# A change to a kernel

A Trainium2 kernel in raw Bass. Each change is traced through the code before it is run; then its result is given, and at the end why.

## The inputs

From the reference program:

~~~python
kernel_name = 'mk_perceiver_d1_seqx_r8_c9bd00'
~~~

The reference program's inputs, by name, type and shape:

~~~text
x: float32 [16, 32, 512]
ctx_4096: float32 [16, 512, 512]
L0_xattn_Wq: float32 [512, 512]
L0_xattn_Wk: float32 [512, 128]
L0_xattn_Wv: float32 [512, 128]
L0_xattn_Wo: float32 [512, 512]
L0_attn_Wq: float32 [512, 512]
L0_attn_Wk: float32 [512, 128]
L0_attn_Wv: float32 [512, 128]
L0_attn_Wo: float32 [512, 512]
L0_ffn_weight_q3: int8 [8192, 12]
L0_ffn_weight_norm: float32 [8192, 1]
L0_ffn_bias: float32 [512]
~~~

## The kernel

This version passes the check below. Parts that the changes do not touch are left out, as marked.

~~~python
from contextlib import ExitStack
import numpy as np
import concourse.bass as bass
from concourse import mybir
from concourse.alu_op_type import AluOpType as ALU
F32 = mybir.dt.float32
F32R = mybir.dt.float32r
BF16 = mybir.dt.bfloat16
I32 = mybir.dt.int32
U8 = mybir.dt.uint8
ACT = mybir.ActivationFunctionType
AX = mybir.AxisListType.X
P = 128
B, S, D, KEYS = 16, 32, 512, 512
HEADS, G, HD = 32, 8, 16
R = HEADS // G
KV = G * HD
C = D // P
KT = KEYS // P
TOK = B * S
TILES = TOK // P
BPT = P // S
GS = 32
SCALE = float(HD) ** -0.5
EPS = 1e-5
MASKED = -1e30
NGRP = D * TILES // GS
NTRIP = NGRP * GS // 8
CHUNKED = ("residual1", "queries", "keys_values")
STEPS = [(step, c) for step in ("residual1", "normalise1", "transpose1", "queries", "keys_values", "heads_to_columns",
# ... lines 31 to 37 stand in the diff
         (15, 5): [(9, 0), (10, 0), (11, 0), (12, 0)], (15, 7): [(4, 1)], (16, 0): [(13, 0), (5, 1)],
         (16, 2): [(6, 1), (7, 1)], (16, 3): [(8, 1)], (16, 5): [(9, 1), (10, 1), (11, 1)],
         (16, 7): [(12, 1), (13, 1)], (17, 1): [(0, 2), (1, 2)], (17, 2): [(2, 2), (3, 2), (14, 0)],
         (17, 4): [(4, 2), (14, 1)], (17, 7): [(5, 2)]}
LATE = [(0, 3), (1, 3), (2, 3), (3, 3), (6, 2), (7, 2), (8, 2), (4, 3), (9, 2), (10, 2), (5, 3), (11, 2), (12, 2),
# ... lines 43 to 46 left out
K_PART = (0, 0, 0, 1, 1, 2)
Q_PART = (0, 1, 2, 0, 1, 0)
SLOTS = len(K_PART)
STACK = SLOTS * HD
HALF = G // 2
MROWS = 3 * HALF
ROWS = STACK + MROWS
VW = HD + 1
TILE = 32
def constants():
    inv = (1.0 / np.float32(10000.0) ** (np.arange(0, HD, 2, dtype=np.float32)[: HD // 2] / np.float32(HD))).astype(np.float32)
# ... lines 58 to 64 left out
    group_of_row = (np.arange(P)[:, None] // HD == np.arange(G)[None, :]).astype(np.float32)
# ... lines 66 to 72 left out
def perceiver(nc, x_d, ctx_d, xwq_d, xwk_d, xwv_d, xwo_d, swq_d, swk_d, swv_d, swo_d, q3_d, norm_d, bias_d,
              rope_d, causal_d, group_mask_d, batch_mask_d, sel_d, ident_d, out_d):
    xf = x_d.rearrange("b s d -> (b s) d").rearrange("(t p) d -> p t d", p=P)
    of = out_d.rearrange("b s d -> (b s) d").rearrange("(t p) d -> t p d", p=P)
    with ExitStack() as ctx:
# ... lines 78 to 83 left out
        rope = sb("rope_sb", [P, 2, HD])
# ... lines 85 to 87 left out
        bias = sb("bias_sb", [P, D])
# ... lines 89 to 91 left out
        swq_h, swq_l, wT_h, wT_l = (sb(name, [P, C, D], F32R) for name in ("swq_h", "swq_l", "wT_h", "wT_l"))
        cx = sb("cx", [P, 2, KT, D])
# ... lines 94 to 98 left out
        vaug = sb("vaug", [P, 4, KT, G, VW])
        kstack = sb("kstack", [P, 4, G, KEYS], BF16)
        qstack = sb("qstack", [P, G, 4, P], BF16)
# ... lines 102 to 105 left out
        mparts = mwide[:, :, STACK:ROWS].rearrange("p h (k j) -> p h k j", k=3)
        rden = sb("rden", [P, 2, G])
        o_raw = sb("o_raw", [P, 2, P])
        o_sb = sb("o_sb", [P, 2, G, HD])
        oT = sb("oT", [P, TILES, R, P])
        xs = sb("xs", [P, TILES, D])
# ... lines 112 to 114 left out
        q3 = sb("q3_sb", [P, TILES, D // GS * 3], I32)
        wnorm = sb("wnorm", [P, 2, NGRP])
# ... lines 117 to 124 left out
        xwq, xhT, xh, qparts, wnat = carve((2048, 2048, 2048, 3072, 2048))
        pT = region[:, 0:G * KT * P].rearrange("p (g a n) -> p g a n", g=G, a=KT)
# ... lines 127 to 129 left out
        qparts = qparts.bitcast(BF16).rearrange("p (k b r t) -> p k b r t", k=3, b=B, r=R)
        swkv, swo = region[:, 4096:5120], region[:, 5120:7168]
        swkv = swkv.rearrange("p (i c n) -> p i c n", i=2, c=C)
        swo = swo.rearrange("p (r n) -> p r n", r=R)
# ... lines 134 to 138 left out
        old_cx = cx[:].rearrange("p i a d -> p (i a d)")
        old_raw = wkv_raw[:].rearrange("p i c n -> p (i c n)")
        old_kstack = kstack[:].rearrange("p i g n -> p (i g n)").bitcast(F32)
        xnT_h, xnT_l = cT_h, cT_l
        wo = old_cx[:, 0:2048].rearrange("p (r n) -> p r n", r=R)
        swq = old_cx[:, 2048:4096].rearrange("p (c n) -> p c n", c=C)
        q_rot = by_tile(old_cx[:, 2048:4096])
        o2T = q_rot.rearrange("p t (r b n) -> p t r b n", r=R, b=BPT)
# ... lines 147 to 152 left out
        q2T = by_tile(qstack[:].rearrange("p g i n -> p (g i n)").bitcast(F32)).rearrange("p t (b n) -> p t b n", b=BPT)
# ... lines 154 to 156 left out
        scratch = kstack[:, 2:4].rearrange("p a g n -> p (a g n)").bitcast(F32)
        qbytes = scratch[:, 0:3 * NTRIP].bitcast(I32).rearrange("p (n k) -> p n k", k=3)
        qvals = scratch[:, 3 * NTRIP:11 * NTRIP].bitcast(I32).rearrange("p (n k) -> p n k", k=8)
        wq_dg = qstack[:].rearrange("p g i n -> p (g i n)").bitcast(F32).rearrange("p (c r n) -> p c r n", c=C, r=R)
        bits = scratch[:, 11 * NTRIP:15 * NTRIP].bitcast(I32).rearrange("p (k n) -> p k n", k=4)
# ... lines 162 to 170 left out
        b_y = (b_x, b_s)
        b_tx = (b_t, b_x)
        o_rows = b_d[:, 2 * P:4 * P]
        o_cols = b_d[:, 2 * P:3 * P]
# ... lines 175 to 182 stand in the diff
            wq_ordered zeros_ready mwide_ready unpack_step unpacked w_scaled w_step w_ready w_transposed wT_high wT_ready swq_high swq_ready swkv_high swkv_ready pv_zero weights_loaded swkv_loaded swq_loaded tail_weights_loaded
            wo_summed x1_ready xn_transposed xnT_high xnT_ready
            sq_summed sq_turned q_rot_ready skv_summed sk_turned v2_ready k_rot_ready q_transposed q2T_ready spread_ready
            v_spread vbd_ready k_transposed k2T_ready kbd_ready ss_summed smax_ready ss_shifted p2_ready ssum_ready rsum_ready
# ... lines 187 to 194 stand in the diff
         wq_ordered, zeros_ready, mwide_ready, unpack_step, unpacked, w_scaled, w_step, w_ready, w_transposed, wT_high, wT_ready, swq_high, swq_ready, swkv_high, swkv_ready, pv_zero, weights_loaded, swkv_loaded, swq_loaded, tail_weights_loaded,
         wo_summed, x1_ready, xn_transposed, xnT_high, xnT_ready,
         sq_summed, sq_turned, q_rot_ready, skv_summed, sk_turned, v2_ready, k_rot_ready, q_transposed, q2T_ready, spread_ready,
         v_spread, vbd_ready, k_transposed, k2T_ready, kbd_ready, ss_summed, smax_ready, ss_shifted, p2_ready, ssum_ready, rsum_ready,
         p2_scaled, p_transposed, pT2_ready, so_summed, o2T_ready, swo_summed, x2_ready, xn2_transposed, xnT2_high, xnT2_ready, x2b_ready,
# ... lines 200 to 202 left out
        ctx_loaded = [sem(f"ctx_loaded{i}") for i in range(2)]
        kstack_loaded = [sem(f"kstack_loaded{i}") for i in range(4)]
        qstack_loaded = [sem(f"qstack_loaded{i}") for i in range(4)]
        LAST, TRIPS = B + 1, 3
        def slots(eng, slot, start, trips=TRIPS):
            for n in range(start):
                slot(n, 0)
            with eng.Fori(0, trips) as trip:
                for n in range(start, start + 4):
                    slot(n, trip)
            for n in range(start + 4 * trips, LAST + 1):
                slot(n, 0)
        def looped(trip):
            return not isinstance(trip, int)
        def live(m, trip):
            return looped(trip) or 0 <= m < B
        def wait(eng, semaphore, per, m, extra, trip):
            base = per * m + extra
            if looped(trip):
                assert base >= 0
                eng.wait_ge(semaphore, 4 * per * trip + base)
            elif base > 0:
                eng.wait_ge(semaphore, base)
        def wait_ring(eng, semaphores, m, trip, dmas=1):
            ring = len(semaphores)
            base = 16 * dmas * (m // ring + 1)
            if looped(trip):
                eng.wait_ge(semaphores[m % ring], 16 * dmas * (4 // ring) * trip + base)
            elif m >= 0:
                eng.wait_ge(semaphores[m % ring], base)
        def splits_keys(n, g, trip):
            return g == 1 and (looped(trip) or 1 <= n < B - 1)
        def wait_queries(eng, m, trip):
            if looped(trip):
# ... lines 237 to 244 stand in the diff
            return C - 1 if (n, g) == (B - 1, 0) else None
        def count(eng, semaphore, value):
            if value > 0:
                eng.wait_ge(semaphore, value)
        def take(number, t, steps):
# ... lines 250 to 252 left out
            elif (step, "chunks") in steps:
                steps[step, "chunks"](t, c)
            elif c == C - 1:
# ... lines 256 to 264 left out
        def _(sp):
            def load_ctx(m, trip):
                sp.dma_start(cx[:, m % 2], ctx_d[4 * trip + m].rearrange("(p a) d -> p a d", a=KT)).then_inc(ctx_loaded[m % 2], 16)
            def stack_keys(m, part):
                for s in range(SLOTS):
                    if K_PART[s] == part:
                        sp.dma_start(kstack[HD * s:HD * s + HD, m % 4], kparts[:, m % 2, part]).then_inc(kstack_loaded[m % 4], 16)
            def stack_queries(m, trip):
                for s in range(SLOTS):
# ... lines 274 to 283 stand in the diff
                load_ctx(1, 0)
                sp.wait_ge(ctx_transposed, C)
                load_ctx(2, 0)
# ... lines 287 to 301 stand in the diff
                m = n + 1
                if looped(trip):
                    passed, transposed, split = (
                        sp.snap(step * trip + base) for step, base in
                        ((4 * G, max(1, G * (n - 1))), (4 * C, C * m + C), (4, m + 1)))
                else:
                    passed, transposed, split = G * (n - 1), C * m + C, m + 1
                if live(n + 3, trip):
                    sp.wait_ge(ctx_transposed, transposed)
                    load_ctx(n + 3, trip)
                if live(m, trip):
                    if not looped(trip) and m == 2:
# ... lines 314 to 320 stand in the diff
                if live(n + 2, trip) and (looped(trip) or n >= 2):
                    sp.wait_ge(st_ready, passed)
                    stack_queries(n + 2, trip)
            def load_weights(n):
                if n == B - 4:
                    for dst, src in ((rope, rope_d), (causal.bitcast(I32), causal_d), (group_mask, group_mask_d), (batch_mask, batch_mask_d)):
                        sp.dma_start(dst[:], src).then_inc(consts_loaded, 16)
                    sp.dma_start(bias[:], bias_d.partition_broadcast(P)).then_inc(consts_loaded, 16)
                if n == B - 3:
                    for i, w in enumerate((swk_d, swv_d)):
                        sp.dma_start(swkv[:, i], w.rearrange("(c p) n -> p c n", p=P)).then_inc(swkv_loaded, 16)
                    sp.wait_ge(ctx_transposed, C * (B - 1))
                    for g in range(G):
                        sp.dma_start(wo[HD * g:HD * g + HD],
                                     xwo_d[R * HD * g:R * HD * (g + 1)].rearrange("(r d) n -> d r n", r=R)).then_inc(weights_loaded, 16)
# ... lines 336 to 341 stand in the diff
                                     swo_d[R * HD * g:R * HD * (g + 1)].rearrange("(r d) n -> d r n", r=R)).then_inc(tail_weights_loaded, 16)
            opening()
            slots(sp, slot, 2, trips=2)
            for t in range(TILES):
                sp.wait_ge(out_ready, t + 1)
                sp.dma_start(of[t], xn[:, t]).then_inc(out_stored, 16)
            sp.wait_ge(out_stored, 16 * TILES)
        @block.gpsimd
        def _(pool):
            nc.gpsimd.memset(vaug[:, :, :, :, HD:VW], 1.0).then_inc(ones_ready, 1)
# ... lines 352 to 355 left out
            def key_parts(m, trip):
                wait(pool, k_res, 1, m, 1, trip)
                wait_ring(pool, kstack_loaded, m - 2, trip, SLOTS)
                nc.gpsimd.tensor_tensor(kparts[:, m % 2, 1], kres[:], zeros[:], ALU.add).then_inc(k_mid, 1)
                wait(pool, k_mid, 1, m, 1, trip)
                nc.gpsimd.tensor_tensor(kparts[:, m % 2, 2], kres[:], kparts[:, m % 2, 1], ALU.subtract).then_inc(k_low, 1)
            def max_parts(m, half, trip):
# ... lines 363 to 367 left out
                nc.gpsimd.tensor_tensor(maxres[:, half], nm, mparts[:, half, 0], ALU.subtract).then_inc(mpart_res, 1)
# ... lines 369 to 371 left out
                nc.gpsimd.tensor_tensor(mparts[:, half, 2], maxres[:, half], mparts[:, half, 1], ALU.subtract).then_inc(mpart_ready, 1)
            def slot(n, trip):
                if live(n - 1, trip):
                    max_parts(n - 1, 1, trip)
                if splits_keys(n, 1, trip):
# ... lines 377 to 388 stand in the diff
                pool.wait_ge(sq_turned, t + 1)
                nc.gpsimd.tensor_tensor(q_rot[:, t], q_rot[:, t], rotq_b[:, t % 2], ALU.add).then_inc(q_rot_ready, 1)
            def keys_values(t):
                if t == 0:
                    pool.wait_ge(k_low, B)
                    nc.gpsimd.tensor_copy(spread, ident[:].rearrange("p (b k) -> p b k", b=BPT).unsqueeze(2).to_broadcast([P, BPT, HALF, S])
                                          ).then_inc(spread_ready, 1)
                    pool.wait_ge(consts_loaded, 80)
                pool.wait_ge(sk_turned, t + 1)
                nc.gpsimd.tensor_tensor(k_rot[:, t], k_rot[:, t], rotk_b[:, t], ALU.add).then_inc(k_rot_ready, 1)
            def heads_to_columns(t):
                pool.wait_ge(k2T_ready, t + 1)
                nc.gpsimd.tensor_tensor(kbd[:, t], k2T[:, t].rearrange("p (b k) -> p b k", b=BPT).unsqueeze(2).to_broadcast([P, BPT, G, S]),
                                        group_mask[:].unsqueeze(1).unsqueeze(3).to_broadcast([P, BPT, G, S]), ALU.mult).then_inc(kbd_ready, 1)
            def probabilities(t):
                pool.wait_ge(rsum_ready, t + 1)
                nc.gpsimd.tensor_tensor(p2[:, t], p2[:, t], ssum[:, t].unsqueeze(3).to_broadcast([P, BPT, G, S]), ALU.mult).then_inc(p2_scaled, 1)
# ... lines 406 to 412 left out
            wide = wnat.rearrange("p (n k) -> p n k", k=GS)
            def opening():
                pool.wait_ge(wv_high, 1)
                nc.gpsimd.tensor_tensor(wkv_l[:, 1], wkv_raw[:, 1], wkv_h[:, 1].bitcast(F32), ALU.subtract).then_inc(wv_split, 1)
                pool.wait_ge(xwq_loaded, 16)
                for c in (2, 3):
                    nc.gpsimd.tensor_copy(wq_dg[:, c].rearrange("p r (d g) -> p r d g", g=G),
                                          xwq[:, c].rearrange("p (g r d) -> p r d g", g=G, r=R)).then_inc(wq_ordered, 1)
                key_parts(0, 0)
                pool.wait_ge(packed_loaded, 32)
                nc.gpsimd.tensor_copy(qbytes.rearrange("p n k -> p (n k)"),
# ... lines 424 to 438 stand in the diff
                wait(act, k_summed, 1, m, 1, trip)
                wait_ring(act, kstack_loaded, m - 2, trip, SLOTS)
                nc.scalar.activation(kparts[:, m % 2, 0], b_k[:], ACT.Copy).then_inc(k_high, 1)
            def max_rows(m, half, trip):
# ... lines 443 to 445 left out
                nc.scalar.activation(qstack[STACK:ROWS, HALF * half:HALF * half + HALF, m % 4],
                                     m_rows[STACK:ROWS].unsqueeze(1).to_broadcast([MROWS, HALF, P]),
                                     ACT.Copy).then_inc(mrows_ready, 1)
            def slot(n, trip):
                for g in range(G):
                    if splits_keys(n, g, trip):
                        key_high(n + 1, trip)
                    if g == 6 and live(n - 2, trip):
# ... lines 454 to 456 left out
                        nc.scalar.activation(oT[:, tile, :, S * (m % BPT):S * (m % BPT) + S],
                                             o_cols.rearrange("p (r t) -> p r t", r=R), ACT.Copy).then_inc(oT_ready, 1)
                    if g % 2 == 0 and live(n + 2, trip):
                        m, c = n + 2, g // 2
                        wait(act, ctx_transposed, C, m, c + 1, trip)
                        wait(act, v_chunk, C, m - 1, c + 1, trip)
                        nc.scalar.activation(cT_h[:, c], b_tx[c % 2][:], ACT.Copy).then_inc(ctx_high, 1)
# ... lines 464 to 474 left out
                    if g == 3 and live(n + 1, trip):
                        m = n + 1
                        wait(act, v_chunk, C, m, C, trip)
# ... lines 478 to 481 left out
                    if live(n - 1, trip):
# ... lines 483 to 485 left out
                        nc.scalar.activation(pT[:, g], b_c[g % 2][:].rearrange("p (a n) -> p a n", a=KT),
# ... lines 487 to 496 left out
            def split_weights(piece):
                if piece == 0:
                    act.wait_ge(v_chunk, C * B)
# ... lines 500 to 506 left out
            def heads_to_columns(t):
                act.wait_ge(q_transposed, t + 1)
                nc.scalar.activation(q2T[:, t].rearrange("p b (r t) -> p r b t", r=R),
                                     bank_x[t][:].rearrange("p (r b t) -> p r b t", r=R, b=BPT), ACT.Copy).then_inc(q2T_ready, 1)
# ... lines 511 to 522 left out
            def attend(t):
                act.wait_ge(so_summed, t + 1)
                nc.scalar.activation(o2T[:, t].rearrange("p r b t -> p b r t"),
                                     bank_x[t][:].rearrange("p (b r t) -> p b r t", b=BPT, r=R), ACT.Copy).then_inc(o2T_ready, 1)
# ... lines 527 to 531 left out
            def context(m, c):
                act.wait_ge(ctx_transposed, C * m + c + 1)
                count(act, v_chunk, C * (m - 1) + c + 1)
                nc.scalar.activation(cT_h[:, c], (b_first[c] if m == 0 else b_tx[c % 2])[:], ACT.Copy).then_inc(ctx_high, 1)
            def query_high(r):
                act.wait_ge(q_summed, r + 1)
                nc.scalar.activation(qparts[:, 0, :, r], b_c[r % 2][:].rearrange("p (b t) -> p b t", t=S), ACT.Copy).then_inc(q_high, 1)
            def query_mid(r):
                act.wait_ge(q_res, r + 1)
                nc.scalar.activation(qparts[:, 1, :, r], xh[:, r].rearrange("p (b t) -> p b t", t=S), ACT.Copy).then_inc(q_mid, 1)
            def opening():
                act.wait_ge(wk_loaded, 16)
                nc.scalar.activation(wkv_h[:, 0].rearrange("p c (d g) -> p c d g", g=G),
                                     wkv_raw[:, 0].rearrange("p c (g d) -> p c d g", g=G), ACT.Copy).then_inc(wk_high, 1)
                context(0, 0)
                context(0, 1)
                act.wait_ge(wv_loaded, 16)
                nc.scalar.activation(wkv_h[:, 1], wkv_raw[:, 1], ACT.Copy).then_inc(wv_high, 1)
                context(0, 2)
                context(0, 3)
                act.wait_ge(ident_loaded, 16)
                nc.scalar.activation(ident_h[:], ident[:], ACT.Copy).then_inc(identh_ready, 1)
# ... lines 554 to 556 left out
                act.wait_ge(xwq_loaded, 16)
                nc.scalar.activation(wq_dg[:, 0].rearrange("p r (d g) -> p r d g", g=G),
                                     xwq[:, 0].rearrange("p (g r d) -> p r d g", g=G, r=R), ACT.Copy).then_inc(wq_ordered, 1)
                act.wait_ge(v_chunk, C)
# ... lines 561 to 568 left out
                context(1, 2)
                query_mid(0)
                query_high(1)
                context(1, 3)
                query_mid(1)
# ... lines 574 to 579 stand in the diff
            late(steps)
        @block.vector
        def _(dve):
            nc.vector.memset(b_d[:], 0.0).then_inc(pv_zero, 1)
            def normalise(m, trip):
                acc = o_rows.rearrange("p (g v) -> p g v", v=TILE)
                wait(dve, oraw_transposed, 1, m, 1, trip)
                nc.vector.reciprocal(rden[:, m % 2], acc[:, :, HD]).then_inc(rden_ready, 1)
                wait(dve, rden_ready, 1, m, 1, trip)
                nc.vector.tensor_tensor(o_sb[:, m % 2], acc[:, :, 0:HD],
                                        rden[:, m % 2].unsqueeze(2).to_broadcast([P, G, HD]), ALU.mult).then_inc(o_ready, 1)
            def key_residue(m, trip):
                wait(dve, k_high, 1, m, 1, trip)
                wait(dve, k_low, 1, m - 1, 1, trip)
                nc.vector.tensor_tensor(kres[:], b_k[:], kparts[:, m % 2, 0], ALU.subtract).then_inc(k_res, 1)
            def copy_values(m, trip):
                wait(dve, v_transposed, 1, m, 1, trip)
                nc.vector.tensor_copy(vaug[:, m % 4, :, :, 0:HD],
                                      b_v[:].rearrange("p (a g d) -> p a g d", a=KT, g=G)).then_inc(v_ready, 1)
            def slot(n, trip):
                for g in range(G):
# ... lines 601 to 605 left out
                    if splits_keys(n, g, trip):
                        key_residue(n + 1, trip)
# ... lines 608 to 611 left out
                    if g % 2 == 0 and live(n + 2, trip):
                        m, c = n + 2, g // 2
                        wait(dve, ctx_high, C, m, c + 1, trip)
                        nc.vector.tensor_tensor(cT_l[:, c], b_tx[c % 2][:], cT_h[:, c].bitcast(F32), ALU.subtract).then_inc(ctx_low, 1)
                    c = weight_chunk(n, g)
# ... lines 617 to 624 stand in the diff
            def unpack(piece):
                SHR, SHL, AND, OR = ALU.logical_shift_right, ALU.logical_shift_left, ALU.bitwise_and, ALU.bitwise_or
                b0, b1, b2 = (qbytes[:, :, k] for k in range(3))
                shifted = ((0, b0, 0), (1, b0, 3), (3, b1, 1), (4, b1, 4), (6, b2, 2), (7, b2, 5))
                if piece == 0:
                    dve.wait_ge(unpack_step, 1)
                    nc.vector.tensor_scalar(bits[:, 0], b0, 6, 3, SHR, AND).then_inc(unpack_step, 1)
                    nc.vector.tensor_scalar(bits[:, 1], b1, 1, 2, AND, SHL).then_inc(unpack_step, 1)
                    nc.vector.tensor_scalar(bits[:, 2], b1, 7, 1, SHR, AND).then_inc(unpack_step, 1)
                    nc.vector.tensor_scalar(bits[:, 3], b2, 3, 1, AND, SHL).then_inc(unpack_step, 1)
                if 1 <= piece <= 3:
                    for k, byte, shift in shifted[2 * piece - 2:2 * piece]:
                        nc.vector.tensor_scalar(qvals[:, :, k], byte, shift, 7, SHR, AND).then_inc(unpack_step, 1)
                if piece == 4:
                    dve.wait_ge(unpack_step, 11)
                    nc.vector.tensor_tensor(qvals[:, :, 2], bits[:, 0], bits[:, 1], OR).then_inc(unpack_step, 1)
                    nc.vector.tensor_tensor(qvals[:, :, 5], bits[:, 2], bits[:, 3], OR).then_inc(unpack_step, 1)
                if piece == 5:
                    dve.wait_ge(unpack_step, 13)
                    nc.vector.tensor_scalar(wnat, qvals.rearrange("p n k -> p (n k)"), 1.0 / 7.0, None, ALU.mult).then_inc(unpacked, 1)
            def context(m, c):
                dve.wait_ge(ctx_high, C * m + c + 1)
                nc.vector.tensor_tensor(cT_l[:, c], (b_first[c] if m == 0 else b_tx[c % 2])[:], cT_h[:, c].bitcast(F32),
                                        ALU.subtract).then_inc(ctx_low, 1)
            def query_residue(r):
                dve.wait_ge(q_high, r + 1)
                nc.vector.tensor_tensor(xh[:, r].rearrange("p (b t) -> p b t", t=S),
                                        b_c[r % 2][:].rearrange("p (b t) -> p b t", t=S),
                                        qparts[:, 0, :, r], ALU.subtract).then_inc(q_res, 1)
            def query_low(r):
                dve.wait_ge(q_mid, r + 1)
                nc.vector.tensor_tensor(qparts[:, 2, :, r], xh[:, r].rearrange("p (b t) -> p b t", t=S),
                                        qparts[:, 1, :, r], ALU.subtract).then_inc(q_low, 1)
            def opening():
                dve.wait_ge(wk_high, 1)
                nc.vector.tensor_tensor(wkv_l[:, 0].rearrange("p c (d g) -> p c d g", g=G),
                                        wkv_raw[:, 0].rearrange("p c (g d) -> p c d g", g=G),
                                        wkv_h[:, 0].rearrange("p c (d g) -> p c d g", g=G).bitcast(F32), ALU.subtract).then_inc(wk_split, 1)
                for c in range(C):
                    context(0, c)
                dve.wait_ge(x_loaded, 16)
                for t in range(TILES):
                    nc.vector.bn_stats(st[:, t], xs[:, t]).then_inc(ln1_step, 1)
                for t in range(TILES):
                    dve.wait_ge(ln1_step, t + 1)
# ... lines 670 to 697 stand in the diff
                    dve.wait_ge(w_transposed, C)
                    dve.wait_ge(consts_loaded, 80)
                dve.wait_ge((wo_summed, swo_summed)[norm], t + 1)
                nc.vector.tensor_tensor(xs[:, t], (bank_x, bank_y)[norm][t][:], xs[:, t], ALU.add).then_inc((x1_ready, x2_ready)[norm], 1)
                dve.wait_ge((x1_ready, x2_ready)[norm], t + 1)
# ... lines 703 to 707 left out
            def normalise_rows(t, norm):
                dve.wait_ge(ln_std[norm], t + 1)
                if t == 0 and norm == 0:
                    dve.wait_ge(qstack_loaded[(B - 1) % 4], 16 * SLOTS * (B // 4 - 1))
                nc.vector.reciprocal(rstd[:, t:t + 1], rstd[:, t:t + 1]).then_inc(ln_rstd[norm], 1)
                dve.wait_ge(ln_rstd[norm], t + 1)
                nc.vector.tensor_scalar(xn[:, t], xs[:, t], mv[:, t, 0:1], rstd[:, t:t + 1], ALU.subtract, ALU.mult).then_inc(xn_ready[norm], 1)
            def transposed(t, norm):
                dve.wait_ge((xnT_high, xnT2_high)[norm], t + 1)
                nc.vector.tensor_tensor(xnT_l[:, t], (bank_y, bank_x)[norm][t][:], xnT_h[:, t].bitcast(F32),
                                        ALU.subtract).then_inc((xnT_ready, xnT2_ready)[norm], 1)
            def split_weights(piece):
                if piece < 2:
                    dve.wait_ge(swkv_high, piece + 1)
                    nc.vector.tensor_tensor(wkv_l[:, piece], swkv[:, piece], wkv_h[:, piece].bitcast(F32), ALU.subtract).then_inc(swkv_ready, 1)
                else:
                    c = piece - 2
                    dve.wait_ge(swq_high, c + 1)
                    nc.vector.tensor_tensor(swq_l[:, c], swq[:, c], swq_h[:, c].bitcast(F32), ALU.subtract).then_inc(swq_ready, 1)
            def turn(src, a, b, shape, cs, sn, done):
                nc.vector.tensor_tensor(a, src, cs.to_broadcast(shape + [HD]), ALU.mult)
                nc.vector.tensor_tensor(b[..., 0:HD // 2], src[..., HD // 2:HD], sn[..., 0:HD // 2].to_broadcast(shape + [HD // 2]), ALU.mult)
                nc.vector.tensor_tensor(b[..., HD // 2:HD], src[..., 0:HD // 2], sn[..., HD // 2:HD].to_broadcast(shape + [HD // 2]), ALU.mult).then_inc(done, 1)
            cos = rope[:, 0].unsqueeze(1)
            sin = rope[:, 1].unsqueeze(1)
            def queries(t):
                dve.wait_ge(sq_summed, t + 1)
                count(dve, q_rot_ready, t - 1)
                a, b = (v.rearrange("p (r g d) -> p r g d", r=R, g=G) for v in (q_rot[:, t], rotq_b[:, t % 2]))
                turn(bank_x[t][:].rearrange("p (g r d) -> p r g d", g=G, r=R), a, b, [P, R, G], cos.unsqueeze(1), sin.unsqueeze(1), sq_turned)
# ... lines 738 to 742 left out
            def spread_values(t):
                dve.wait_ge(v_spread, t + 1)
                nc.vector.tensor_tensor(vbd[:, t].rearrange("p b (h j d) -> p (b h) j d", h=2, j=HALF),
                                        bank_x[t][:].rearrange("p (x j d) -> p x j d", j=HALF, d=HD),
                                        batch_mask[:].unsqueeze(1).unsqueeze(3).to_broadcast([P, 2 * BPT, HALF, HD]), ALU.mult).then_inc(vbd_ready, 1)
            def scores(t):
                for half in range(2):
# ... lines 750 to 755 left out
                    nc.vector.tensor_tensor(p2[:, t, 2 * half:2 * half + 2], src, top.unsqueeze(3).to_broadcast([P, 2, G, S]), ALU.subtract).then_inc(ss_shifted, 1)
# ... lines 757 to 772 left out
            slots(dve, slot, 2)
            late(steps)
        @block.tensor
        def _(pe):
            def ctx_part(m, c, a, trip):
                if a == 0:
                    if c == 0:
                        wait_ring(pe, ctx_loaded, m, trip)
                    wait(pe, ctx_low, C, m, c - 1, trip)
                    if not looped(trip) and (m, c) == (1, 1):
                        pe.wait_ge(xhT_ready, 1)
                piece = nc.tensor.transpose(b_tx[c % 2][:, P * a:P * a + P], cx[:, m % 2, a, P * c:P * c + P], ident[:])
                if a == KT - 1:
                    piece.then_inc(ctx_transposed, 1)
            def weight_part(c, t):
                if t == 0:
                    pe.wait_ge(w_ready, 1)
                    pe.wait_ge(ctx_low, C * B)
                    count(pe, wT_ready, c - 1)
                at = D * t + P * c
# ... lines 793 to 799 left out
            def project(m, which, c, trip):
                wait(pe, ctx_low, C, m, c + 1, trip)
                if c == 0:
                    wait(pe, v_ready if which else k_res, 1, m, 0, trip)
# ... lines 804 to 807 left out
                if which == 1:
                    last.then_inc(v_chunk, 1)
                elif c == C - 1:
                    last.then_inc(k_summed, 1)
# ... lines 812 to 815 left out
            def times_v(m, half, trip):
                wait(pe, exp_ready, G, m, HALF * (half + 1), trip)
                if half == 0:
                    wait(pe, v_ready, 1, m, 1, trip)
                    wait(pe, oT_ready, 1, m, 0, trip)
                    if not looped(trip) and m == 0:
                        pe.wait_ge(pv_zero, 1)
                for a in range(KT):
                    for j in range(HALF):
                        g = HALF * half + j
                        last = nc.tensor.matmul(b_d[TILE * j:TILE * j + VW, P * half:P * half + P], vaug[:, m % 4, a, g],
                                                pT[:, g, a], start=(a == 0), stop=(a == KT - 1))
                last.then_inc(pv_ready, 1)
            def projections(n, g, trip):
                if not looped(trip) and (n, g) in ((0, 0), (0, 1), (0, 3)):
                    return []
                ahead, which, c = ((1, 0, 3), (1, 1, 2), (2, 0, 0), (1, 1, 3), (2, 0, 1), (2, 1, 0), (2, 0, 2), (2, 1, 1))[g]
                return [(n + ahead, which, c)] if live(n + ahead, trip) else []
            def slot(n, trip):
                for g in range(G):
                    if live(n, trip):
# ... lines 837 to 842 stand in the diff
                    if g == 4 and live(n + 1, trip):
                        wait(pe, vT_ready, 1, n + 1, 1, trip)
                        for a in range(KT):
                            last = nc.tensor.transpose(b_v[:, P * a:P * a + P], vT[:, P * a:P * a + P], ident[:])
# ... lines 847 to 850 left out
                    for second in range(2):
                        ctx_ahead(n, g, second, trip)
                        if n == B - 2:
# ... lines 854 to 868 left out
                    if live(n - 1, trip):
                        m = n - 1
                        wait(pe, exp_ready, G, m, g - 1, trip)
                        if not looped(trip) and (m, g) == (0, 0):
                            pe.wait_ge(q_res, R)
                        if g % HALF == 0:
                            wait(pe, mrows_ready, 2, m, g // HALF + 1, trip)
                        for a in range(KT):
                            last = nc.tensor.matmul(b_c[g % 2][:, P * a:P * a + P], kstack[0:ROWS, m % 4, g, P * a:P * a + P],
                                                    qstack[0:ROWS, g, m % 4], start=True, stop=True)
                        last.then_inc(st_ready, 1)
                    if g == 1 and live(n - 1, trip):
                        max_rows(n - 1, 1, trip)
                    if g == 1 and live(n - 2, trip):
                        times_v(n - 2, 1, trip)
                    if g == 6 and live(n, trip):
# ... lines 885 to 891 stand in the diff
                    if g == 6 and live(n - 1, trip):
                        times_v(n - 1, 0, trip)
                    early(n, g, steps)
            def rows_by(lhsT, weight, chunks, out, done):
                for c in range(chunks):
                    last = nc.tensor.matmul(out, lhsT(c), weight(c), start=(c == 0), stop=(c == chunks - 1))
                last.then_inc(done, 1)
            def three_passes(x_h, x_l, w_h, w_l, out, done, chunks=range(C)):
                for c in chunks:
                    for i, (x, w) in enumerate(((x_h, w_h), (x_h, w_l), (x_l, w_h))):
                        last = nc.tensor.matmul(out, x[:, P * c:P * c + P], w(c), start=(c == 0 and i == 0), stop=(c == C - 1 and i == 2))
                if c == C - 1:
                    last.then_inc(done, 1)
            def residual1(t, r):
# ... lines 906 to 908 left out
                for semaphore, value in ((k_res, B), (wT_ready, C), (exp_ready, G * B))[t:t + 1]:
                    pe.wait_ge(semaphore, value)
                last = nc.tensor.matmul(bank_x[t][:], oT[:, t, r], wo[:, r], start=(r == 0), stop=(r == R - 1))
                if r == R - 1:
                    last.then_inc(wo_summed, 1)
            def transpose_rows(t, norm):
                pe.wait_ge(xn_ready[norm], t + 1)
                for semaphore, value in ((v_ready, B), (max_ready, G * B), (exp_ready, G * B))[t:t + 1] if norm == 0 else ():
# ... lines 917 to 929 left out
            def heads_to_columns(t):
                pe.wait_ge(q_rot_ready, t + 1)
                for r in range(R):
# ... lines 933 to 969 left out
            def residual2(t):
# ... lines 971 to 973 left out
                rows_by(lambda r: o2T[:, t, r].rearrange("p b t -> p (b t)"), lambda r: swo[:, r], R, bank_y[t][:], swo_summed)
# ... lines 975 to 982 left out
                         heads_to_columns=heads_to_columns, spread_values=spread_values, scores=scores,
                         transpose_probabilities=transpose_probabilities, attend=attend, residual2=residual2,
                         transpose2=lambda t: transpose_rows(t, 1), feed_forward=feed_forward)
            def warm(passes):
# ... lines 987 to 994 stand in the diff
            def first_queries_of(r):
                pe.wait_ge(xhT_ready, TILES)
                pe.wait_ge(wq_ordered, C)
                count(pe, q_res, r - 1)
                for c in range(C):
                    last = nc.tensor.matmul(b_c[r % 2][:], wq_dg[:, c, r], xhT[:, c], start=(c == 0), stop=(c == C - 1))
                last.then_inc(q_summed, 1)
            def next_context(m, c):
                for a in range(KT):
# ... lines 1004 to 1016 stand in the diff
                pe.wait_ge(wv_split, 1)
                for c in range(C):
                    project(0, 1, c, 0)
                warm(4)
                pe.wait_ge(ctx_low, C)
# ... lines 1022 to 1027 left out
                for a in range(KT):
# ... lines 1029 to 1043 left out
            slots(pe, slot, 4, trips=2)
# ... lines 1045 to 1047 left out
def kernel(**inputs):
# ... lines 1049 to 1061 left out
    out = nc.dram_tensor("out_dram", (B, S, D), F32, kind="ExternalOutput").ap()
# ... lines 1063 to 1065 left out
~~~

## The check

Each version is built for the chip and then run in the instruction-level simulator with its race detector on. The run must end, and the outputs must be finite and agree with the reference within bounds. A version can fail by a data race, a semaphore race, a deadlock, NaN or inf, wrong values, a read of memory that it has not written, or a refusal by the build. The simulator fills memory that was never written with NaN and refuses most reads of bytes that still belong to an earlier tile.

## Change 1, to the kernel above

~~~diff
--- before.py
+++ after.py
@@ -31,7 +31,6 @@
                                 "spread_values", "scores", "probabilities", "transpose_probabilities", "attend",
                                 "residual2", "normalise2", "transpose2", "feed_forward")
          for c in range(C if step in CHUNKED else 1)]
-UNPACK_AT = {(0, 1): 1, (0, 3): 2, (0, 5): 3, (0, 7): 4, (1, 1): 5}
 SPLIT_AT = {(14, 3): 2, (14, 4): 3, (14, 5): 4, (14, 6): 5, (14, 7): 0, (15, 0): 1}
 EARLY = {(14, 3): [(0, 0)], (14, 5): [(1, 0)], (14, 7): [(2, 0)], (15, 0): [(3, 0), (4, 0)],
          (15, 1): [(5, 0), (0, 1)], (15, 2): [(1, 1), (6, 0), (7, 0)], (15, 3): [(2, 1)], (15, 4): [(8, 0), (3, 1)],
@@ -175,8 +174,8 @@
         m_rows = b_d[:, 3 * P:3 * P + P // 2].bitcast(BF16)
         b_first = (b_t, b_x, b_s, b_c[0])
         bank_x, bank_y = (b_k, b_t, b_c[0], b_x), (b_v, b_s, b_c[1], b_d)
-        names = """first_half wk_loaded wv_loaded consts_loaded ident_loaded x_loaded xwq_loaded sel_loaded packed_loaded
-            wk_high wv_high wk_split wv_split first_queries identh_ready ones_ready ctx_transposed ctx_high ctx_low k_summed v_chunk k_high k_res
+        names = """wk_loaded wv_loaded consts_loaded ident_loaded x_loaded xwq_loaded first_sel sel_loaded packed_loaded
+            wk_high wv_high wk_split wv_split first_queries next_queries identh_ready ones_ready ctx_transposed ctx_high ctx_low k_summed v_chunk k_high k_res
             k_mid k_low vT_ready v_transposed v_ready s_ready max_ready mpart_high mpart_res mpart_mid mpart_ready
             m_transposed mrows_ready st_ready exp_ready pv_ready oraw_ready oraw_transposed rden_ready o_ready o_transposed oT_ready
             ln1_step ln1_var ln1_std xh_ready xh_transposed xhT_ready q_summed q_high q_res q_mid q_low
@@ -187,8 +186,8 @@
             p2_scaled p_transposed pT2_ready so_summed o2T_ready swo_summed x2_ready xn2_transposed xnT2_high xnT2_ready x2b_ready
             ffn_summed out_ready out_stored"""
         sems = {name: sem(name) for name in names.split()}
-        (first_half, wk_loaded, wv_loaded, consts_loaded, ident_loaded, x_loaded, xwq_loaded, sel_loaded, packed_loaded,
-         wk_high, wv_high, wk_split, wv_split, first_queries, identh_ready, ones_ready, ctx_transposed, ctx_high, ctx_low, k_summed, v_chunk, k_high, k_res,
+        (wk_loaded, wv_loaded, consts_loaded, ident_loaded, x_loaded, xwq_loaded, first_sel, sel_loaded, packed_loaded,
+         wk_high, wv_high, wk_split, wv_split, first_queries, next_queries, identh_ready, ones_ready, ctx_transposed, ctx_high, ctx_low, k_summed, v_chunk, k_high, k_res,
          k_mid, k_low, vT_ready, v_transposed, v_ready, s_ready, max_ready, mpart_high, mpart_res, mpart_mid, mpart_ready,
          m_transposed, mrows_ready, st_ready, exp_ready, pv_ready, oraw_ready, oraw_transposed, rden_ready, o_ready, o_transposed, oT_ready,
          ln1_step, ln1_var, ln1_std, xh_ready, xh_transposed, xhT_ready, q_summed, q_high, q_res, q_mid, q_low,
@@ -237,8 +236,15 @@
                 eng.wait_ge(qstack_loaded[m % 4], 16 * SLOTS * trip + 16 * SLOTS * (m // 4))
             elif m == 0:
                 eng.wait_ge(first_queries, 16 * SLOTS)
+            elif m == 1:
+                eng.wait_ge(next_queries, 16 * SLOTS)
             elif m >= 4:
                 eng.wait_ge(qstack_loaded[m % 4], 16 * SLOTS * (m // 4))
+        def first_queries_part(eng, part, start, end, done):
+            for s in range(SLOTS):
+                if Q_PART[s] == part:
+                    eng.dma_start(qstack[HD * s:HD * s + HD, :, start:end].rearrange("p g b n -> p g (b n)"),
+                                  qparts[:, part, start:end].rearrange("p b r t -> p (b r t)")).then_inc(done, 16)
         def weight_chunk(n, g):
             if n == B - 2 and g in (2, 4, 6):
                 return g // 2 - 1
@@ -274,10 +280,8 @@
                     sp.dma_start(qstack[HD * s:HD * s + HD, :, m % 4],
                                  qparts[:, Q_PART[s], 4 * trip + m].rearrange("p r t -> p (r t)")).then_inc(qstack_loaded[m % 4], 16)
             def opening():
-                first, half = ctx_d[0].rearrange("(p a) d -> p a d", a=KT), D // 2
-                sp.dma_start(cx[:, 0, :, 0:half], first[:, :, 0:half]).then_inc(first_half, 16)
                 sp.dma_start(wkv_raw[:, 0], xwk_d.rearrange("(c p) m -> p c m", p=P)).then_inc(wk_loaded, 16)
-                sp.dma_start(cx[:, 0, :, half:D], first[:, :, half:D]).then_inc(ctx_loaded[0], 16)
+                load_ctx(0, 0)
                 sp.dma_start(wkv_raw[:, 1], xwv_d.rearrange("(c p) m -> p c m", p=P)).then_inc(wv_loaded, 16)
                 sp.dma_start(xs[:], xf).then_inc(x_loaded, 16)
                 sp.dma_start(xwq, xwq_d.rearrange("(c p) n -> p c n", p=P)).then_inc(xwq_loaded, 16)
@@ -287,15 +291,16 @@
                 sp.dma_start(q3[:], q3_d.rearrange("(t p g) k -> p t (g k)", t=TILES, p=P)).then_inc(packed_loaded, 16)
                 sp.dma_start(wnorm[:, 0].rearrange("p (t g) -> p t g", t=TILES),
                              norm_d.rearrange("(t p g) a -> p t (g a)", t=TILES, p=P)).then_inc(packed_loaded, 16)
+                for i in range(2):
+                    sp.dma_start(kstack[STACK:ROWS, i].bitcast(I32), sel_d).then_inc(first_sel, 16)
                 for part, done in enumerate((k_high, k_mid, k_low)):
                     sp.wait_ge(done, 1)
                     stack_keys(0, part)
-                for part, done in enumerate((q_high, q_mid, q_low)):
+                for part, done in ((0, q_high), (2, q_low)):
                     sp.wait_ge(done, R)
-                    for s in range(SLOTS):
-                        if Q_PART[s] == part:
-                            sp.dma_start(qstack[HD * s:HD * s + HD].rearrange("p g b n -> p g (b n)"),
-                                         qparts[:, part, 0:4].rearrange("p b r t -> p (b r t)")).then_inc(first_queries, 16)
+                    first_queries_part(sp, part, 0, 1, first_queries)
+                for part in range(3):
+                    first_queries_part(sp, part, 1, 4, next_queries)
             def slot(n, trip):
                 if not looped(trip):
                     load_weights(n)
@@ -314,7 +319,6 @@
                         sp.wait_ge(unpacked, 1)
                         for i in (2, 3):
                             sp.dma_start(kstack[STACK:ROWS, i].bitcast(I32), sel_d).then_inc(sel_loaded, 16)
-                        sp.wait_ge(sel_loaded, 64)
                     for part, done in enumerate((k_high, k_mid, k_low)):
                         sp.wait_ge(done, split)
                         stack_keys(m, part)
@@ -336,6 +340,7 @@
                 if n == B - 2:
                     sp.wait_ge(ctx_transposed, C * B)
                     sp.dma_start(swq, swq_d.rearrange("(c p) n -> p c n", p=P)).then_inc(swq_loaded, 16)
+                if n == B - 1:
                     sp.wait_ge(qstack_loaded[(B - 1) % 4], 16 * SLOTS * (B // 4 - 1))
                     for g in range(G):
                         sp.dma_start(swo[HD * g:HD * g + HD],
@@ -377,12 +382,6 @@
                     key_parts(n + 1, trip)
                 if live(n, trip):
                     max_parts(n, 0, trip)
-                if n == 1:
-                    pool.wait_ge(unpacked, 1)
-                    nc.gpsimd.tensor_tensor(wide, wide, wnorm[:, 1].unsqueeze(2).to_broadcast([P, NGRP, GS]), ALU.mult).then_inc(w_step, 1)
-                if n == 2:
-                    pool.wait_ge(w_step, 1)
-                    nc.gpsimd.tensor_tensor(wide, wide, wnorm[:, 0].unsqueeze(2).to_broadcast([P, NGRP, GS]), ALU.subtract).then_inc(w_ready, 1)
                 for g in range(G):
                     early(n, g, steps)
             def queries(t):
@@ -424,15 +423,17 @@
                                       q3[:].rearrange("p t n -> p (t n)").bitcast(U8)).then_inc(unpack_step, 1)
                 nc.gpsimd.tensor_scalar(wnorm[:, 1], wnorm[:, 0], 2.0, None, ALU.mult).then_inc(w_scaled, 1)
                 pool.wait_ge(w_scaled, 1)
+                pool.wait_ge(unpacked, 1)
+                nc.gpsimd.tensor_tensor(wide, wide, wnorm[:, 1].unsqueeze(2).to_broadcast([P, NGRP, GS]), ALU.mult).then_inc(w_step, 1)
                 key_parts(1, 0)
+                pool.wait_ge(w_step, 1)
+                nc.gpsimd.tensor_tensor(wide, wide, wnorm[:, 0].unsqueeze(2).to_broadcast([P, NGRP, GS]), ALU.subtract).then_inc(w_ready, 1)
             opening()
-            slots(pool, slot, 3)
+            slots(pool, slot, 2)
             late(steps)
         @block.scalar
         def _(act):
             act.dma_start(ident[:], ident_d).then_inc(ident_loaded, 16)
-            for i in range(2):
-                act.dma_start(kstack[STACK:ROWS, i].bitcast(I32), sel_d).then_inc(sel_loaded, 16)
             act.wait_ge(zeros_ready, 1)
             nc.scalar.activation(rstd[:, 0:1], zeros[:, 0:1], ACT.Sqrt)
             def key_high(m, trip):
@@ -574,6 +575,8 @@
                 for r in (2, 3):
                     query_high(r)
                     query_mid(r)
+                act.wait_ge(q_mid, R)
+                first_queries_part(act, 1, 0, 1, first_queries)
                 key_high(1, 0)
             opening()
             slots(act, slot, 2)
@@ -617,8 +620,6 @@
                     if c is not None:
                         dve.wait_ge(wT_high, c + 1)
                         nc.vector.tensor_tensor(wT_l[:, c], b_tx[c % 2][:], wT_h[:, c].bitcast(F32), ALU.subtract).then_inc(wT_ready, 1)
-                    if (n, g) in UNPACK_AT:
-                        unpack(UNPACK_AT[n, g])
                     if (n, g) in SPLIT_AT:
                         split_weights(SPLIT_AT[n, g])
                     early(n, g, steps)
@@ -670,28 +671,34 @@
                     nc.vector.bn_aggr(mv[:, t], st[:, t]).then_inc(ln1_step, 1)
                 dve.wait_ge(ln1_step, 2 * TILES)
                 nc.vector.tensor_scalar(mv[:, :, 1], mv[:, :, 1], EPS, None, ALU.add).then_inc(ln1_var, 1)
-                key_residue(0, 0)
                 dve.wait_ge(ln1_std, 1)
                 nc.vector.reciprocal(rstd[:], rstd[:]).then_inc(ln1_step, 1)
                 dve.wait_ge(ln1_step, 2 * TILES + 1)
                 for t in range(TILES):
                     nc.vector.tensor_scalar(xh[:, t], xs[:, t], mv[:, t, 0:1], rstd[:, t:t + 1], ALU.subtract, ALU.mult).then_inc(xh_ready, 1)
+                key_residue(0, 0)
                 dve.wait_ge(xwq_loaded, 16)
                 nc.vector.tensor_copy(wq_dg[:, 1].rearrange("p r (d g) -> p r d g", g=G),
                                       xwq[:, 1].rearrange("p (g r d) -> p r d g", g=G, r=R)).then_inc(wq_ordered, 1)
                 copy_values(0, 0)
                 context(1, 0)
                 context(1, 1)
+                unpack(0)
+                unpack(1)
                 query_residue(0)
                 context(1, 2)
                 query_low(0)
+                unpack(2)
+                unpack(3)
                 query_residue(1)
                 context(1, 3)
                 query_low(1)
-                unpack(0)
-                for r in (2, 3):
-                    query_residue(r)
-                    query_low(r)
+                unpack(4)
+                query_residue(2)
+                query_low(2)
+                unpack(5)
+                query_residue(3)
+                query_low(3)
                 key_residue(1, 0)
             def residual(t, norm):
                 if t == 0 and norm == 0:
@@ -837,6 +844,8 @@
                         if g == 0:
                             wait_ring(pe, kstack_loaded, n, trip, SLOTS)
                             wait_queries(pe, n, trip)
+                            if not looped(trip) and n == 3:
+                                pe.wait_ge(sel_loaded, 32)
                         wait(pe, max_ready, G, n, g, trip)
                         nc.tensor.matmul(b_s[:], qstack[0:STACK, g, n % 4], kstack[0:STACK, n % 4, g],
                                          start=True, stop=True).then_inc(s_ready, 1)
@@ -885,7 +894,7 @@
                         if not looped(trip) and n == 0:
                             pe.wait_ge(identh_ready, 1)
                             pe.wait_ge(mwide_ready, 1)
-                            pe.wait_ge(sel_loaded, 32)
+                            pe.wait_ge(first_sel, 32)
                         if live(n - 2, trip):
                             wait(pe, oT_ready, 1, n - 1, 0, trip)
                         max_rows(n, 0, trip)
@@ -987,8 +996,8 @@
                 for _ in range(passes):
                     nc.tensor.matmul(b_c[1][:], zeros[:, 0:P], zeros[:], start=True, stop=True)
             def first_context(c):
-                if c % 2 == 0:
-                    pe.wait_ge((first_half, ctx_loaded[0])[c // 2], 16)
+                if c == 0:
+                    pe.wait_ge(ctx_loaded[0], 16)
                 for a in range(KT):
                     last = nc.tensor.transpose(b_first[c][:, P * a:P * a + P], cx[:, 0, a, P * c:P * c + P], ident[:])
                 last.then_inc(ctx_transposed, 1)
@@ -1004,13 +1013,13 @@
                     ctx_part(m, c, a, 0)
             def opening():
                 pe.wait_ge(zeros_ready, 1)
-                warm(6)
+                warm(14)
                 pe.wait_ge(ident_loaded, 16)
                 first_context(0)
                 first_context(1)
-                warm(3)
                 first_context(2)
                 first_context(3)
+                warm(4)
                 pe.wait_ge(wk_split, 1)
                 for c in range(C):
                     project(0, 0, c, 0)
~~~

### Trace

1. The hunks in diff order.
- UNPACK_AT goes.
- Semaphores: `first_half` goes; `first_sel` and `next_queries` arrive, in the names and in the tuple.
- `wait_queries` gains m == 1; `first_queries_part` is new (qstack, qparts).
- SP opening: context 0 becomes one DMA on `ctx_loaded[0]`; sel loads for kstack 0 and 1 move from ACT to SP on `first_sel`; first query DMAs split into batch 0 and batches 1 to 3, on SP and ACT.
- SP slot: `sp.wait_ge(sel_loaded, 64)` goes. The swo load moves from n == B-2 to n == B-1.
- Pool: both `wide` multiply/subtract steps move into the opening; its slots start at 2 instead of 3.
- DVE: unpack pieces move into the opening; `key_residue(0, 0)` moves behind xh.
- PE: `sel_loaded` 32 wait at n == 3, `first_sel` wait at n == 0, one context wait, warm counts 14 and 4 on b_c[1].

2. Names. The string and the tuple both read `xwq_loaded first_sel sel_loaded packed_loaded` and `wv_split first_queries next_queries identh_ready`. The two orders agree. No printed line still uses `first_half` or `UNPACK_AT`. The semaphore list grows by one net.

3. Does context 0 keep its count? `load_ctx(0, 0)` writes cx[:, 0] and adds 16 to `ctx_loaded[0]`; `first_context(0)` waits for 16. `load_ctx(2, 0)` follows `sp.wait_ge(ctx_transposed, C)` and raises the total to 32, which `wait_ring` for m = 2 asks: 16 * (2//2 + 1) = 32. All four chunks are now transposed behind the full-tile wait.

4. Query counts. Q_PART = (0,1,2,0,1,0) gives three copies of part 0, two of part 1, one of part 2. For batch 0, SP issues 3 + 1 and ACT issues 2: 6 * 16 = 96 on `first_queries`, and PE waits for 96. Can the two queues confuse that wait? It asks for the whole total, so no subset meets it. `next_queries` gets 6 * 16 = 96 from the last SP loop. PE waits for it at m == 1; m = 2 and 3 have no wait, but PE passed m = 1 already and that DMA group covers 1:4. For m = 4, `qstack_loaded[0]` reaches 96, as asked.

5. Do those DMAs overwrite wq_dg too early? wq_dg covers all of qstack (4 * 4 * 128 fp32 = 8192 bytes against 8 * 4 * 128 * 2 = 8192). Its reader is `first_queries_of`, ending in `q_summed`. SP waits `q_high` R; ACT raised that after `act.wait_ge(q_summed, r + 1)` for r = 3. ACT's own DMAs follow the same wait plus `act.wait_ge(q_mid, R)`, so the data of part 1 is complete and not merely issued. SP reads part 1 for batches 1 to 3 without a direct `q_mid` wait: is it ordered? SP waited `q_low` R, and DVE raised the fourth only after `dve.wait_ge(q_mid, r + 1)`. Ordered.

6. Shapes: the destination for 0:1 is [16, 8, 128], source [128, 128]; for 1:4, [16, 8, 384] and [128, 384]. In both, the merged (b n) and (b r t) are contiguous runs. Rows reach 95, so ACT's `mrows` writes in rows 96 to 107 stay apart.
WAR at slot 0: `stack_queries(4)` waits `st_ready` 8, all score matmuls of m = 0, and PE had waited for `first_queries`. Slot 1 works alike with 16 and `next_queries`.

7. sel rows. `first_sel` receives 2 * 16 = 32; PE waits for 32 at n = 0, g = 6. The first matmul reading kstack[0:ROWS] is for m = 0, in slot 1. The s matmul reads only 0:STACK. For kstack 2 the SP waits `unpacked` and issues onto `sel_loaded`. With the 64 wait gone, does PE read rows 96 to 107 of slot 2 early? The read for m = 2 sits in slot n = 3, after `if not looped(trip) and n == 3: pe.wait_ge(sel_loaded, 32)`. PE runs `slots(pe, slot, 4, trips=2)`, so n = 3 is unrolled and the wait exists. Total is 32, covering index 3 as well.

8. Unpack order. scratch is kstack[:, 2:4]: 15 * 256 = 3840 fp32 of 4096. `unpack_step`: Pool 1, piece 0 adds 4 (5), pieces 1 to 3 add 6 (11), piece 4 waits 11 and adds 2 (13), piece 5 waits 13. All pieces are called, in order 0 to 5. The same-engine read-after-write, which the Trainium skill says needs a semaphore on VectorE, is covered by waits 11 and 13. SP first touches kstack 2 at m == 2, behind `unpacked`. wnat is its own carve, 9216 to 11264, apart from qparts at 6144 to 9216.

9. Is there a cycle? DVE: `key_residue(0)` needs `k_high` 1. Pool `key_parts(0)` needs `k_res` 1, then `packed_loaded` 32 (SP issues both before any wait of its own), then qbytes. DVE `unpack(0)` needs that. Pool then waits `unpacked`, from DVE piece 5, which precedes `query_residue(3)`. DVE in between waits `q_high` and `q_mid` up to 2 and contexts of m = 1. Pool's `wq_ordered` copies came earlier, so queries do not wait on Pool's new stall. Pool `key_parts(1)` needs `k_res` 2, from the last opening line of DVE, which needs only `k_low` 1 and ACT's `key_high(1)`. No cycle in the printed lines.

10. `key_residue(0)` now follows `dve.wait_ge(ln1_std, 1)` and xh. ACT's line for `ln1_std` is left out, as are PE's xh transposes, so their banks cannot be read. The printed guard on b_k is that `project(1, 0, 0)` waits `k_res` 1, itself independent of DVE's order.

11. Pool wide steps: `w_scaled` and `unpacked` precede the multiply, `w_step` precedes the subtract, so the cross-core caution for GpSimd is met by waits. PE still waits `w_ready`.

12. Pool slots from 2: loop covers n = 2..5 over three trips, thus 2 to 13; 14 to 17 unrolled. `key_parts(3)` at n = 2 has ring m-2 = 1, base 96, nonnegative; n = 5 has m = 6, ring index 0, base 192. Parity of m % 2 holds across trips of 4. `max_parts(1, 1)` is partly left out; its m is at least 1. Now `early(14, g)` runs on Pool: entries (0,0), (1,0), (2,0) are residual1 chunks, for which no printed Pool function exists.

13. swo at n = 15: the wait is `qstack_loaded[3]` at 96 * 3 = 288, reached by m = 7, 11, 15, issued in slot 13. It protects qparts at 6144 to 7168. SP's slot 15 is unrolled (2 to 9 looped). `tail_weights_loaded` keeps its total.

14. Warm matmuls write only b_c[1], while b_first[3] is b_c[0]; nothing reads the bank there.

15. Weighing: no certain fault appears. The remaining doubt is the unseen PE and ACT opening lines against the moved `key_residue(0)`. The riskiest new access is the split load of qstack over wq_dg, closed by `sp.wait_ge(done, R)` on `q_high` and by `act.wait_ge(q_mid, R)`. The forecast is a pass.

Verdict before the run: it passes the check (chance of passing: 83 in 100).

### Result

The version passed the check. It also gave the right result on a Trainium2 chip.

## Why change 1 passed

A near version failed with a semaphore race:

~~~text
SemaphoreRace: PE (I-2450) waits for semaphore $106 sel_loaded >= 32, which can be met by SP (I-62) (incremented it to 16), SP (I-63) (incremented it to 32) and also by SP (I-99) (incremented it to 48), SP (I-100) (incremented it to 64): on hardware the wait may pass after either.
~~~

From that version to this one:

~~~diff
--- before.py
+++ after.py
@@ -175,5 +175,5 @@
         b_first = (b_t, b_x, b_s, b_c[0])
         bank_x, bank_y = (b_k, b_t, b_c[0], b_x), (b_v, b_s, b_c[1], b_d)
-        names = """wk_loaded wv_loaded consts_loaded ident_loaded x_loaded xwq_loaded sel_loaded packed_loaded
+        names = """wk_loaded wv_loaded consts_loaded ident_loaded x_loaded xwq_loaded first_sel sel_loaded packed_loaded
             wk_high wv_high wk_split wv_split first_queries next_queries identh_ready ones_ready ctx_transposed ctx_high ctx_low k_summed v_chunk k_high k_res
             k_mid k_low vT_ready v_transposed v_ready s_ready max_ready mpart_high mpart_res mpart_mid mpart_ready
@@ -187,5 +187,5 @@
             ffn_summed out_ready out_stored"""
         sems = {name: sem(name) for name in names.split()}
-        (wk_loaded, wv_loaded, consts_loaded, ident_loaded, x_loaded, xwq_loaded, sel_loaded, packed_loaded,
+        (wk_loaded, wv_loaded, consts_loaded, ident_loaded, x_loaded, xwq_loaded, first_sel, sel_loaded, packed_loaded,
          wk_high, wv_high, wk_split, wv_split, first_queries, next_queries, identh_ready, ones_ready, ctx_transposed, ctx_high, ctx_low, k_summed, v_chunk, k_high, k_res,
          k_mid, k_low, vT_ready, v_transposed, v_ready, s_ready, max_ready, mpart_high, mpart_res, mpart_mid, mpart_ready,
@@ -293,5 +293,5 @@
                              norm_d.rearrange("(t p g) a -> p t (g a)", t=TILES, p=P)).then_inc(packed_loaded, 16)
                 for i in range(2):
-                    sp.dma_start(kstack[STACK:ROWS, i].bitcast(I32), sel_d).then_inc(sel_loaded, 16)
+                    sp.dma_start(kstack[STACK:ROWS, i].bitcast(I32), sel_d).then_inc(first_sel, 16)
                 for part, done in enumerate((k_high, k_mid, k_low)):
                     sp.wait_ge(done, 1)
@@ -846,5 +846,5 @@
                             wait_queries(pe, n, trip)
                             if not looped(trip) and n == 3:
-                                pe.wait_ge(sel_loaded, 64)
+                                pe.wait_ge(sel_loaded, 32)
                         wait(pe, max_ready, G, n, g, trip)
                         nc.tensor.matmul(b_s[:], qstack[0:STACK, g, n % 4], kstack[0:STACK, n % 4, g],
@@ -895,5 +895,5 @@
                             pe.wait_ge(identh_ready, 1)
                             pe.wait_ge(mwide_ready, 1)
-                            pe.wait_ge(sel_loaded, 32)
+                            pe.wait_ge(first_sel, 32)
                         if live(n - 2, trip):
                             wait(pe, oT_ready, 1, n - 1, 0, trip)
~~~

The sel rows could most easily have broken. Four DMAs bring them in: two in SP's opening for kstack 0 and 1, two in SP's slot for kstack 2 and 3 behind `sp.wait_ge(unpacked, 1)`. In the near version all four incremented `sel_loaded`, and PE waited for 32 of a possible 64. The message names exactly this: SP I-62 and I-63 reach 32, but I-99 and I-100 can also meet the wait.

This change moves unpacking into DVE's opening, so `unpacked` no longer follows PE's slot 0. In the kernel before it, piece 5 ran at `(1, 1)`. That likely placed the later increments after PE's early wait; part of DVE's slot is left out.

Here the opening pair increments only `first_sel`, and `pe.wait_ge(first_sel, 32)` asks its full total. The later pair alone fills `sel_loaded`, and `pe.wait_ge(sel_loaded, 32)` at n == 3 precedes the score matmul for m = 2. That PE wait takes over from the removed `sp.wait_ge(sel_loaded, 64)`, which had held back `stack_keys`.

The deciding rule fits the message: where DMAs increment a semaphore, a DMA's increment that a wait does not count must be ordered after that wait or after the increments that it counts. The DMA page supports it, since DMAs in flight on one semaphore can fill each other's count. The run passed the check and gave the right result on a chip.

The trace in hindsight. The forecast was right. Step 7 decided it: separate totals of 32 on `first_sel` and `sel_loaded`. It never asked whether later increments could meet the early wait, the fault of the near version.

Step 9 is false twice, harmlessly. "SP issues both before any wait of its own": `sp.wait_ge(ctx_transposed, C)` comes before the `packed_loaded` DMAs; PE's first transposes meet it. "waits `q_high` and `q_mid` up to 2": `query_residue(2)` and `query_low(2)` precede `unpack(5)`, so the waits reach 3. ACT does not need `unpacked` in its printed lines, so no cycle follows.

Steps 9 and 10 lean on left-out opening lines, and step 12 on the unseen body of `early`. The pass settles these doubts for the check.

To carry over. When a producer is moved earlier, check every wait for part of a semaphore's total: DMAs that it gates may now increment before that wait passes. If they are ordered neither after that wait nor after the increments that it counts, give each group of DMAs its own semaphore and wait for that group's whole total.
